# A change to a kernel

A Trainium2 kernel in raw Bass. Each change is traced through the code before it is run; then its result is given, and at the end why.

## The inputs

The reference program's inputs, by name, type and shape:

~~~text
x: float32 [16, 128, 128]
ctx_1024: float32 [16, 128, 128]
L0_xattn_igate_w: float32 [8, 384]
L0_xattn_igate_b: float32 [8]
L0_xattn_fgate_w: float32 [8, 384]
L0_xattn_fgate_b: float32 [8]
L0_xattn_ln_scale: float32 [128]
L0_ffn_k0: bool [256, 512]
L0_ffn_k1: bool [512, 512]
L0_ffn_k2: bool [512, 128]
L0_ffn_s0: float32 []
L0_ffn_s1: float32 []
L0_ffn_s2: float32 []
~~~

## The kernel

This version passes the check below. Parts that the changes do not touch are left out, as marked.

~~~python
from contextlib import ExitStack
import concourse.bass as bass
from concourse import mybir
F32 = mybir.dt.float32
F16 = mybir.dt.float16
BF16 = mybir.dt.bfloat16
U8 = mybir.dt.uint8
ALU = mybir.AluOpType
ACT = mybir.ActivationFunctionType
B, S, D = 16, 128, 128
NH = 8
DH = D // NH
GB = 4
NG = B // GB
FG = 2
NF = B // FG
FFN_LAG = 5
F = 512
FT = F // 128
FU = 2
ACT_HEADS = 2
FB = 3
LAST = 2 * FT // FU
VW = 32
ONE = DH
TOK = FG * S
XR = 3 * GB
LN_EPS = 1e-5
EPS = 1e-6
LOWEST = -3.0e38
DIRECT = GB
QT = 4
QH = NH // QT
NEVER = 1e30
QK_SCALE = 1.0 / DH ** 0.5
X2_SCALE = 2.0 ** 12
W0_SCALE = 2.0 ** -4
W1_SCALE = 2.0 ** -9
OUT_SCALE = 8.0 / (X2_SCALE * W0_SCALE * W1_SCALE)
def ffn_of_slot(n):
    f, r = divmod(n - FFN_LAG, FG)
    early, late = (([(f - 1, 3)], [(f, 0), (f, 1)]), ([(f - 1, LAST)], [(f, 2)]))[r]
    return tuple([(i, m) for i, m in part if 0 <= i < NF] for part in (early, late))
Y, Z = NF - 2, NF - 1
TAIL = [(Y - 2, LAST), (Y - 1, 2), (Y - 1, 3), (Y, 0), (Y, 1), (Y - 1, LAST), (Y, 2), (Z, 0), (Z, 1), (Y, 3), (Z, 2),
        (Y, LAST), (Z, 3), (Z, LAST)]
SUMS = [at for n in range(B) for part in ffn_of_slot(n) for at in part] + TAIL
HIDDEN_SUMS = [at for at in SUMS if at[1] < LAST]
def opens_pair(n):
    return (n - FFN_LAG) % FG == 0 and 0 <= n - FFN_LAG < B
def sums_to(f, m):
    return SUMS.index((f, m)) + 1
def hidden_to(f, m):
    return HIDDEN_SUMS.index((f, m)) + 1
def xattn_ffn(nc, x, ctx_in, igate_w, igate_b, fgate_w, fgate_b, ln_scale, k0, k1, k2, s0, s1, s2, running_max, out):
    with ExitStack() as stack:
        def sb(name, shape, dt=F32):
            return stack.enter_context(nc.sbuf_tensor(name, shape, dt))
        def ps(name, shape, dt=F32):
            return stack.enter_context(nc.psum_tensor(name, shape, dt))
        def sem(name):
            return stack.enter_context(nc.semaphore(name))
# ... lines 63 to 73 left out
        s_in = sb("s_in", [128, 3])
        s_work = sb("s_work", [128, 8])
        k0_in = sb("k0_in", [128, 2, F], U8)
        k1_in = sb("k1_in", [128, FT, F], U8)
        k2_in = sb("k2_in", [128, FT, D], U8)
        w0 = sb("w0", [128, F], F16)
        w1 = sb("w1", [128, FT, F], F16)
        w2 = sb("w2", [128, FT, D], F16)
        xs = sb("xs", [128, B, D])
        cs_in = sb("cs_in", [128, B, D])
# ... lines 84 to 109 left out
        x1 = sb("x1", [128, XR, D])
# ... lines 111 to 117 left out
        h1 = sb("h1", [128, 2, FT, 2, TOK], F16)
        h2 = sb("h2", [128, 2, FT, 2, TOK], F16)
        outb = sb("outb", [128, 2, FG, D])
        pS = ps("pS", [128, QT, 4, S])
        pO = ps("pO", [128, 4, S])
        pF = [ps(f"pF{i}", [128, 2, TOK], F32) for i in range(FB)]
# ... lines 124 to 165 left out
        o_turned = sem("o_turned")
        o_read = sem("o_read")
        h_stats = sem("h_stats")
        h_centre = sem("h_centre")
        hx_rstd = sem("hx_rstd")
        x_stats = sem("x_stats")
        x1_ready = sem("x1_ready")
        x2_ready = sem("x2_ready")
        x2_high = sem("x2_high")
        x2_low = sem("x2_low")
        x2_turned = sem("x2_turned")
        x2T_ready = sem("x2T_ready")
        ffn_sums = sem("ffn_sums")
        ffn_high = sem("ffn_high")
        ffn_low = sem("ffn_low")
        out_ready = sem("out_ready")
        out_stored = [sem(f"out_stored{p}") for p in range(2)]
        dve_own = sem("dve_own")
        act_own = sem("act_own")
        pool_own = sem("pool_own")
        def group_rows(dram, g):
            return dram[GB * g:GB * (g + 1)].rearrange("b s d -> s b d")
        def ffn_place(f, m):
            if f == Z:
                return pS[:, {0: 1, 1: 2, 2: 3, 3: 0, LAST: 1}[m]].rearrange("p (a h) s -> p a (h s)", h=2)
            return pF[{0: 1, 1: 0, 2: 1, 3: 2, LAST: 2}[m]][:, :]
        def whole(bank):
            return bank[:, :].rearrange("p a (h s) -> p (a h) s", s=S)
        def direct_place(n, h):
            return whole(pF[h // 4])[:, h % 4]
        def turn_place(g, part):
            if g == 1:
                return pS[:, 1 - part]
            return whole(pF[{(0, 1): 1, (0, 0): 2}.get((g, part), 1 - part)])
        def gate_place(g):
            return whole(pF[2])[:, 0:2]
        def am_place(g):
            if g == 0:
                return pO[:, 2:4]
            return whole(pF[2])[:, 2:4]
        def x2_turn(f):
            bank = pS[:, 0, 0:2].rearrange("p h s -> p (h s)") if f == Z else pF[0][:, 0]
            return bank.bitcast(F16).rearrange("p (e t) -> p e t", e=2)
        def hidden(f, m, part):
            tile = FU * m % FT
            return (h1 if m < LAST // 2 else h2)[:, f % 2, tile:tile + FU, part]
        def spread_head(queue, g, h):
            queue.dma_start(q_heads[DH * h:DH * (h + 1), g % 2, :, h % QH],
                            qcT[DH * h:DH * (h + 1), g % 3, :, 0]).then_inc(heads_spread[g % 2], 16)
        def store(sp, f):
            sp.wait_ge(out_ready, f + 1)
            sp.dma_start(out[FG * f:FG * (f + 1)].rearrange("b s d -> s b d"),
                         outb[:, f % 2]).then_inc(out_stored[f % 2], 16)
        block = stack.enter_context(nc.Block())
        @block.sync
        def _(sp):
            def load_x(g):
                sp.dma_start(xs[:, GB * g:GB * (g + 1)], group_rows(x, g)).then_inc(x_loaded[g], 16)
            def load_ctx(g):
                sp.dma_start(cs_in[:, GB * g:GB * (g + 1)], group_rows(ctx_in, g)).then_inc(ctx_loaded[g], 16)
            load_x(0)
            for n, bias in enumerate((igate_b, fgate_b)):
                sp.dma_start(bias_in[:, n:n + 1], bias.rearrange("(h a) -> h a", a=1)).then_inc(gatew_loaded, 16)
            load_x(1)
            load_ctx(1)
            for k_dram, k_in in ((k0, k0_in), (k1, k1_in), (k2, k2_in)):
                sp.dma_start(k_in[:, :, :], k_dram.rearrange("(c p) n -> p c n", p=128)).then_inc(ffnw_loaded, 16)
            load_x(2)
            def spread_heads(g):
                sp.wait_ge(q_heads_cleared[g % 2], 1)
                if g >= 2:
                    sp.wait_ge(scores_ready, 2 * GB * (g - 1))
                sp.wait_ge(turned_out, 2 * (g + 1))
                for h in range(ACT_HEADS if g == 0 else 0, NH):
                    spread_head(sp, g, h)
            spread_heads(0)
            load_x(3)
            load_ctx(2)
            load_ctx(3)
            spread_heads(1)
            for g in range(1, NG):
                p = g % 2
                sp.wait_ge(max_ready, g + 1)
                sp.dma_start(running_max[g], max_row[:, p, :]).then_inc(max_stored, 16)
                sp.wait_ge(max_stored, 16 * g)
                if g >= 3:
                    sp.wait_ge(exp_ready, GB * (g - 2))
                for j in range(GB):
                    sp.dma_start(maxb[:, p, j], running_max[g:g + 1, 32 * j:32 * j + NH].broadcast_to(
                        [128, NH, S])).then_inc(max_spread[p][j], 16)
                if g + 1 < NG:
                    spread_heads(g + 1)
            for f in range(NF):
                store(sp, f)
            for p in range(2):
                sp.wait_ge(out_stored[p], 16 * (NF // 2))
        @block.tensor
        def _(pe):
            def turn(g, part):
                if part == 1:
                    pe.wait_ge(ctx_loaded[g], 16)
                else:
                    pe.wait_ge(xn_ready, GB * (g + 1))
                if g == 2:
                    pe.wait_ge(direct_read, 2 * DIRECT - part)
                if g == 3:
                    pe.wait_ge(turned_out, 2 * g - part)
                for n in range(GB * g, GB * (g + 1)):
                    last = pe.transpose(turn_place(g, part)[:, n % GB], cs_in[:, n] if part == 1 else xn[:, n % (2 * GB)], ident[:, :])
                last.then_inc(turned, 1)
            def gates(g):
                if g == 0:
                    pe.wait_ge(gatew_ready, 1)
                pe.wait_ge(turned_out, 2 * (g + 1))
                if g >= 2:
                    pe.wait_ge(am_taken, g)
                for n in range(2):
                    for part, w in enumerate((wq, wkv)):
                        for j in range(GB):
                            last = pe.matmul(gate_place(g)[32 * j:32 * j + VW, n], w[:, n, :], qcT[:, g % 3, j, part],
                                             start=(part == 0), stop=(part == 1))
                last.then_inc(gates_ready, 1)
            def turn_a(g):
                pe.wait_ge(a_ready, g + 1)
                if g >= 1:
                    pe.wait_ge(am_taken, g)
                pe.transpose(am_place(g)[:, 0], a_row[:, :], ident[:, :]).then_inc(am_turned, 1)
            def turn_m(g):
                pe.wait_ge(m_ready, g + 1)
                if g == 0:
                    pe.wait_ge(aT_ready, 1)
                pe.transpose(am_place(g)[:, 1], m_row[:, :], ident[:, :]).then_inc(am_turned, 1)
            def bar(n, half):
                if n >= 1:
                    pe.wait_ge(direct_read, 2 * (n - 1) + half + 1)
                pe.matmul(whole(pF[half]), ident_b[:, :], above[:, :].unsqueeze(1).broadcast_to([128, 4, S]),
                          start=True, stop=False)
            def spread_max(n, half):
                pe.wait_ge(max_ready, 1)
                rows = slice(32 * n, 32 * (n + 1))
                for h in range(4 * half, 4 * half + 4):
                    last = pe.matmul(direct_place(n, h), ident[rows, 32 * n + h:32 * n + h + 1].broadcast_to([32, 128]),
                                     max_row[rows, 0], start=False, stop=(h % 4 == 3))
                last.then_inc(direct_spread, 1)
            def bar_and_spread(n, half):
                bar(n, half)
                spread_max(n, half)
            def scores(n):
# ... lines 314 to 318 left out
                for q in range(QT):
                    if n >= 1 and q % 2 == 0:
                        pe.wait_ge(c_ready, 2 * (n - 1) + q // 2 + 1)
                    rows = slice(32 * q, 32 * (q + 1))
                    last = pe.matmul(pS[:, q, 0:QH].rearrange("p h s -> p (h s)"), qcT[rows, g % 3, j, 1],
                                     q_heads[rows, g % 2, j].rearrange("p h s -> p (h s)"), start=True, stop=True)
                    if q % 2 == 1:
                        last.then_inc(scores_ready, 1)
            def weigh(n):
                pe.wait_ge(vals_ready, n + 1)
                if n == 0:
                    pe.wait_ge(am_taken, 1)
                else:
                    pe.wait_ge(o_read, n)
                for half in range(2):
                    pe.wait_ge(c_ready, 2 * n + half + 1)
                    for i in range(4):
                        h = 4 * half + i
                        last = pe.matmul(pO[32 * i:32 * i + VW, half], vals[:, n // GB % 2, n % GB, h],
                                         cmat[:, n % 2, h], start=True, stop=True)
                last.then_inc(pv_ready, 1)
            def turn_o(n):
                pe.wait_ge(oT_ready, n + 1)
                for half in range(2):
                    last = pe.transpose(pO[:, 2 + half], oT[:, n % 2, half], ident[:, :])
                last.then_inc(o_turned, 1)
            def turn_x2(f):
                pe.wait_ge(x2_low, FG * (f + 1))
                if f == 0:
                    pe.wait_ge(turned_out, 7)
                elif f == Z:
                    pe.wait_ge(c_ready, 2 * B)
                else:
                    pe.wait_ge(ffn_low, hidden_to(f - 1, 1))
                for j in range(FG):
                    for part in range(2):
                        last = pe.transpose(x2_turn(f)[:, part, S * j:S * (j + 1)], x2p[:, (FG * f + j) % (2 * FG), part],
                                            ident16[:, :])
                last.then_inc(x2_turned, 1)
            def ffn(f, m):
                if m == 0:
                    if f == 0:
                        pe.wait_ge(turned_out, 8)
                    elif f < Z:
                        pe.wait_ge(ffn_low, hidden_to(f - 1, 2))
                if m == 3:
                    if f == 0:
                        pe.wait_ge(am_taken, NG)
                    elif f < Z:
                        pe.wait_ge(out_ready, f)
                bank = ffn_place(f, m)
                if m == LAST:
                    for j in range(FG):
                        for k in range(FT):
                            if j == 0 and k % FU == 0:
                                pe.wait_ge(ffn_low, hidden_to(f, LAST // 2 + (k // FU if f == Z else 1)))
                            for part in range(2):
                                last = pe.matmul(bank[:, 0, D * j:D * (j + 1)], h2[:, f % 2, k, part, S * j:S * (j + 1)],
                                                 w2[:, k], start=(k == 0 and part == 0),
                                                 stop=(k == FT - 1 and part == 1))
                    last.then_inc(ffn_sums, 1)
                    return
                for u in range(FU):
                    tile = (FU * m + u) % FT
                    columns = slice(128 * tile, 128 * (tile + 1))
                    if m < LAST // 2:
                        if m == 0:
                            pe.wait_ge(w02_ready, 2)
                            pe.wait_ge(x2T_ready, f + 1)
                        for part in range(2):
                            last = pe.matmul(bank[:, u], w0[:, columns], x2T[:, f % 2, part],
                                             start=(part == 0), stop=(part == 1))
                    else:
                        pe.wait_ge(w1_ready, 2)
                        for k in range(FT):
                            if u == 0 and k % FU == 0:
                                pe.wait_ge(ffn_low, hidden_to(f, k // FU))
                            for part in range(2):
                                last = pe.matmul(bank[:, u], w1[:, k, columns], h1[:, f % 2, k, part],
                                                 start=(k == 0 and part == 0), stop=(k == FT - 1 and part == 1))
                last.then_inc(ffn_sums, 1)
            def keep_busy(products):
                for _ in range(products):
                    pe.matmul(pS[:, QT - 1, 0], ident[:, :], ident[:, :], start=True, stop=True)
            pe.wait_ge(ident_ready, 1)
            keep_busy(8)
            pe.wait_ge(consts_ready, 1)
            pe.wait_ge(gatew_loaded, 16 * 4)
            for part in range(3):
                last = pe.transpose(pF[0][0:D, 0, 2 * NH * part:2 * NH * (part + 1)], gate_rows[:, D * part:D * (part + 1)],
                                    ident[0:2 * NH, 0:2 * NH])
            for j in range(GB):
                last = pe.matmul(pF[0][32 * j:32 * j + VW, 0, 6 * NH:6 * NH + 2], ident[0:NH, 0:VW], bias_in[:, :], start=True, stop=True)
            last.then_inc(gatew_turned, 1)
            turn(0, 1)
            keep_busy(8)
            turn(0, 0)
# ... lines 416 to 430 left out
            for n in range(B):
# ... lines 432 to 454 left out
                if opens_pair(n):
                    turn_x2((n - FFN_LAG) // FG)
                if n == 5:
                    turn(3, 0)
                for f, m in early:
                    ffn(f, m)
                if 0 <= n - 1 < B:
                    turn_o(n - 1)
                if n in (1, 2):
                    bar_and_spread(n + 1, 1)
                for f, m in late:
                    ffn(f, m)
            weigh(B - 1)
            ffn(Y - 2, LAST)
            turn_o(B - 1)
            ffn(Y - 1, 2)
            turn_x2(Y)
            ffn(Y - 1, 3)
            ffn(Y, 0)
            ffn(Y, 1)
            ffn(Y - 1, LAST)
            ffn(Y, 2)
            turn_x2(Z)
            ffn(Z, 0)
            ffn(Z, 1)
            ffn(Y, 3)
            ffn(Z, 2)
            ffn(Y, LAST)
            ffn(Z, 3)
            ffn(Z, LAST)
        @block.scalar
        def _(act):
            own = [0]
            def step(ins):
                own[0] += 1
                ins.then_inc(act_own, 1)
                act.wait_ge(act_own, own[0])
            def turn_out(g, part):
                act.wait_ge(turned, 2 * g + 2 - part)
                if g == 3:
                    act.wait_ge(scores_ready, 2 * GB)
                act.copy(qcT[:, g % 3, :, part], turn_place(g, part)).then_inc(turned_out, 1)
            def gate_logs(g):
                act.wait_ge(gates_ready, g + 1)
                if g >= 1:
                    act.wait_ge(a_ready, g)
                step(act.activation(f_abs[:, :], gate_place(g)[:, 1], ACT.Abs, bias=gate_b[:, 1:2]))
                act.activation(f_drop[:, :], gate_place(g)[:, 1], ACT.Relu, bias=gate_b[:, 2:3], scale=-1.0)
                step(act.activation(f_exp[:, :], f_abs[:, :], ACT.Exp, scale=-1.0))
                act.activation(f_ln[:, :], f_exp[:, :], ACT.Ln, bias=1.0).then_inc(f_ln_ready, 1)
            def ffn_weights_1(part):
                act.wait_ge(ffns_ready, 1)
                act.wait_ge(ffnw_loaded, 16 * 3)
                rows = slice(2 * part, 2 * part + 2)
                act.activation(w1[:, rows, :], k1_in[:, rows, :], ACT.Identity, bias=s_work[:, 6:7],
                               scale=s_work[:, 5:6]).then_inc(w1_ready, 1)
            def em_row(g):
                return em[:, g % 3].rearrange("p j h -> p (j h)")
            def take_a(g):
                act.wait_ge(am_turned, 1 if g == 0 else 2 * g + 2)
                act.copy(aT[:, g % 3].rearrange("p j h -> p (j h)"), am_place(g)[:, 0]).then_inc(aT_ready, 1)
            def take_m(g):
                act.wait_ge(am_turned, 2 * g + 2)
                if g >= 3:
                    act.wait_ge(o_read, GB * (g - 2))
                act.activation(em_row(g), am_place(g)[:, 1], ACT.Exp, scale=-1.0).then_inc(am_taken, 1)
            def em_guard(g):
                act.wait_ge(am_taken, g + 1)
                act.activation(em_row(g), em_row(g), ACT.Copy, bias=EPS).then_inc(am_ready, 1)
            def decay(n, heads):
# ... lines 525 to 535 left out
                for h in heads:
                    source = direct_place(n, h) if n < DIRECT else maxb[:, g % 2, j, h]
                    last = act.activation(dmat[:, n % 2, h], source, ACT.Exp,
                                          bias=aT[:, g % 3, j, h:h + 1], scale=-1.0)
                if n < DIRECT:
                    last.then_inc(direct_read, 1)
                elif heads[-1] == NH - 1:
                    last.then_inc(exp_ready, 1)
            def take_o(n):
                act.wait_ge(pv_ready, n + 1)
                if n >= 2:
                    act.wait_ge(o_turned, n - 1)
                act.copy(oT[:, n % 2], pO[:, 0:2]).then_inc(oT_ready, 1)
            def take_x2T(f):
                act.wait_ge(x2_turned, f + 1)
                if f >= 2:
                    act.wait_ge(ffn_sums, sums_to(f - 2, LAST // 2 - 1))
                act.copy(x2T[:, f % 2], x2_turn(f)).then_inc(x2T_ready, 1)
            def x2_take_high(n):
                act.wait_ge(x2_ready, n + 1)
                if n >= 2 * FG:
                    act.wait_ge(x2_turned, n // FG - 1)
                act.copy(x2p[:, n % (2 * FG), 0], x2[:, n % 2]).then_inc(x2_high, 1)
            def high(f, m):
                if m == LAST:
                    return
                act.wait_ge(ffn_sums, sums_to(f, m))
                act.activation(hidden(f, m, 0), ffn_place(f, m), ACT.Relu).then_inc(ffn_high, 1)
            act.preload_act_table_set("natural_log_exp_and_others")
            act.dma_start(cs_in[:, 0:GB], group_rows(ctx_in, 0)).then_inc(ctx_loaded[0], 16)
            act.dma_start(gate_rows[0:NH, :], igate_w).then_inc(gatew_loaded, 16)
            act.dma_start(gate_rows[NH:2 * NH, :], fgate_w).then_inc(gatew_loaded, 16)
            act.dma_start(lns[:, :], ln_scale.rearrange("(a d) -> a d", a=1).broadcast_to([128, D])).then_inc(lns_loaded, 16)
            for i, s in enumerate((s0, s1, s2)):
                act.dma_start(s_in[:, i:i + 1], s.rearrange("(a d) -> a d", a=1).broadcast_to([128, 1])).then_inc(ffns_loaded, 16)
            act.wait_ge(consts_ready, 1)
            turn_out(0, 1)
            turn_out(0, 0)
            for h in range(ACT_HEADS):
                if h == 0:
                    act.wait_ge(q_heads_cleared[0], 1)
                    act.wait_ge(turned_out, 2)
                spread_head(act, 0, h)
            gate_logs(0)
# ... lines 580 to 587 left out
            for n in range(B):
                for f, m in ffn_of_slot(n - 1)[1]:
                    high(f, m)
                if n in (4, 6):
                    gate_logs(n // 2)
# ... lines 593 to 600 left out
                if opens_pair(n):
                    take_x2T((n - FFN_LAG) // FG)
                if n == 3:
                    turn_out(2, 0)
# ... lines 605 to 614 left out
                for f, m in ffn_of_slot(n)[0]:
                    high(f, m)
                if 0 <= n - 3 < B:
                    x2_take_high(n - 3)
                if n in (1, 2):
                    ffn_weights_1(n - 1)
            high(Y - 1, 0)
            take_o(B - 1)
            high(Y - 1, 1)
            x2_take_high(B - 3)
            high(Y - 1, 2)
            take_x2T(Y)
            x2_take_high(B - 2)
            high(Y - 1, 3)
            high(Y, 0)
            high(Y, 1)
            x2_take_high(B - 1)
            high(Y, 2)
            take_x2T(Z)
            high(Z, 0)
            high(Z, 1)
            high(Y, 3)
            high(Z, 2)
            high(Z, 3)
        @block.vector
        def _(dve):
            own = [0]
            def mark(ins):
                own[0] += 1
                ins.then_inc(dve_own, 1)
                return own[0]
            def step(ins):
                dve.wait_ge(dve_own, mark(ins))
            def q_statistics(n):
                if n >= B:
                    return None
                if n % GB == 0:
                    dve.wait_ge(x_loaded[n // GB], 16)
                return mark(dve.bn_stats(st_q[:, n % GB], xs[:, n]))
            def q_moments(n, stats):
                if n >= B:
                    return
                dve.wait_ge(dve_own, stats)
                if n >= GB:
                    dve.wait_ge(q_rstd, n - GB + 1)
                dve.bn_aggr(mv_q[:, n % GB], st_q[:, n % GB]).then_inc(q_stats, 1)
            def norm_q(n):
                if n >= B:
                    return
                dve.wait_ge(q_rstd, n + 1)
                dve.wait_ge(q_stats, n + 1)
                if n >= 2 * GB and n % GB == 0:
                    dve.wait_ge(turned, 2 * (n // GB - 1))
                dve.tensor_scalar(xn[:, n % (2 * GB)], xs[:, n], mv_q[:, n % GB, 0:1], rs_q[:, n % GB:n % GB + 1],
                                  ALU.subtract, ALU.mult).then_inc(xn_ready, 1)
            def gate_scans(g):
                dve.wait_ge(f_ln_ready, g + 1)
                step(dve.tensor_tensor_scan(cumf[:, :], f_drop[:, :], f_ln[:, :], 0.0, ALU.add, ALU.add))
                if g >= 1:
                    dve.wait_ge(am_turned, 2 * g)
                dve.scalar_tensor_tensor(out=a_row[:, :], in0=gate_place(g)[:, 0], scalar=gate_b[:, 0:1], in1=cumf[:, :],
                                         op0=ALU.add, op1=ALU.add).then_inc(a_ready, 1)
                dve.wait_ge(a_ready, g + 1)
                if g == 2:
# ... lines 679 to 681 left out
                dve.tensor_tensor_scan(max_row[:, g % 2], a_row[:, :], a_row[:, :], LOWEST,
                                       ALU.max, ALU.max).then_inc(max_ready, 1)
                dve.wait_ge(max_ready, g + 1)
                dve.tensor_tensor(m_row[:, :], max_row[:, g % 2], cumf[:, :], ALU.subtract).then_inc(m_ready, 1)
            def make_c(n):
                if n < DIRECT:
                    dve.wait_ge(direct_read, 2 * n + 2)
                else:
                    dve.wait_ge(exp_ready, n - DIRECT + 1)
                if n >= 2:
                    dve.wait_ge(pv_ready, n - 1)
                for half in range(2):
                    part = slice(4 * half, 4 * half + 4)
                    dve.wait_ge(scores_ready, 2 * n + half + 1)
                    dve.scalar_tensor_tensor(out=cmat[:, n % 2, part].rearrange("p (q h) s -> p q (h s)", h=QH),
                                             in0=pS[:, QH * half:QH * half + QH, 0:QH].rearrange("p q h s -> p q (h s)"), scalar=QK_SCALE,
                                             in1=dmat[:, n % 2, part].rearrange("p (q h) s -> p q (h s)", h=QH),
                                             op0=ALU.mult, op1=ALU.mult).then_inc(c_ready, 1)
            def by_head(n):
                return pO[:, 2:4].rearrange("p a (i v) -> p (a i) v", v=VW)
            def normalizer_1(n):
                dve.wait_ge(o_turned, n + 1)
                dve.wait_ge(am_ready, n // GB + 1)
                return mark(dve.scalar_tensor_tensor(out=den[:, n % 2], in0=by_head(n)[:, :, ONE], scalar=EPS,
                                                     in1=em[:, n // GB % 3, n % GB, 0:NH],
                                                     op0=ALU.subtract, op1=ALU.max, reverse0=True))
            def normalizer_2(n, before):
                dve.wait_ge(dve_own, before)
                return mark(dve.scalar_tensor_tensor(out=den[:, n % 2], in0=by_head(n)[:, :, ONE], scalar=EPS,
                                                     in1=den[:, n % 2], op0=ALU.add, op1=ALU.max))
            def normalizer_3(n, before):
                dve.wait_ge(dve_own, before)
                return mark(dve.reciprocal(den[:, n % 2], den[:, n % 2]))
            def head_out(n, before):
                dve.wait_ge(dve_own, before)
                dve.tensor_tensor(hatt[:, n % 2].rearrange("p (h d) -> p h d", d=DH), by_head(n)[:, :, 0:DH],
                                  den[:, n % 2].unsqueeze(2).broadcast_to([128, NH, DH]), ALU.mult).then_inc(o_read, 1)
            def h_statistics(n):
                dve.wait_ge(o_read, n + 1)
                return mark(dve.bn_stats(st_h[:, n % 2], hatt[:, n % 2]))
            def h_moments(n, before):
                dve.wait_ge(dve_own, before)
                dve.bn_aggr(mv_hx[:, n % 2, 0], st_h[:, n % 2]).then_inc(h_stats, 1)
            def h_centred(n):
                if n == 0:
                    dve.wait_ge(lns_ready, 1)
                dve.wait_ge(h_stats, n + 1)
                dve.scalar_tensor_tensor(out=hsc[:, n % 2], in0=hatt[:, n % 2], scalar=mv_hx[:, n % 2, 0, 0:1],
                                         in1=lns[:, :], op0=ALU.subtract, op1=ALU.mult).then_inc(h_centre, 1)
            def residual(n):
                if not 0 <= n < B:
                    return
                if n >= XR and n % FG == 0:
                    dve.wait_ge(out_ready, (n - XR) // FG + 1)
                dve.wait_ge(h_centre, n + 1)
                dve.wait_ge(hx_rstd, n + 1)
                dve.scalar_tensor_tensor(out=x1[:, n % XR], in0=hsc[:, n % 2], scalar=rs_hx[:, n % 2, 0:1],
                                         in1=xs[:, n], op0=ALU.mult, op1=ALU.add).then_inc(x1_ready, 1)
            def x_statistics(n):
                dve.wait_ge(x1_ready, n + 1)
                return mark(dve.bn_stats(st_x[:, n % 2], x1[:, n % XR]))
            def x_moments(n, before):
                dve.wait_ge(dve_own, before)
                dve.bn_aggr(mv_hx[:, (n + 1) % 2, 1], st_x[:, n % 2]).then_inc(x_stats, 1)
            def norm_x(n):
                if not 0 <= n < B:
                    return
                e = n % 2
                dve.wait_ge(hx_rstd, n + 2)
                dve.wait_ge(x_stats, n + 1)
                if n >= 2:
                    dve.wait_ge(x2_low, n - 1)
                dve.tensor_scalar(x2[:, e], x1[:, n % XR], mv_hx[:, 1 - e, 1, 0:1], rs_hx[:, 1 - e, 1:2],
                                  ALU.subtract, ALU.mult).then_inc(x2_ready, 1)
            def low(f, m):
                if m == LAST:
                    dve.wait_ge(ffn_sums, sums_to(f, m))
                    if f >= 2:
                        dve.wait_ge(out_stored[f % 2], 16 * (f // 2))
                    dve.scalar_tensor_tensor(out=outb[:, f % 2].rearrange("p j d -> p (j d)"), in0=ffn_place(f, m)[:, 0],
                                             scalar=s_work[:, 7:8],
                                             in1=x1[:, FG * f % XR:FG * f % XR + FG].rearrange("p j d -> p (j d)"),
                                             op0=ALU.mult, op1=ALU.add).then_inc(out_ready, 1)
                    return
                dve.wait_ge(ffn_high, hidden_to(f, m))
                dve.scalar_tensor_tensor(out=hidden(f, m, 1), in0=ffn_place(f, m), scalar=0.0, in1=hidden(f, m, 0),
                                         op0=ALU.max, op1=ALU.subtract).then_inc(ffn_low, 1)
            def ffn_weights_0_2():
                dve.wait_ge(ffnw_loaded, 16 * 3)
                step(dve.tensor_tensor(w0[:, :], k0_in[:, 0], k0_in[:, 1], ALU.subtract))
                dve.wait_ge(ffns_ready, 1)
                dve.tensor_scalar(w0[:, :], w0[:, :], s_work[:, 4:5], None, ALU.mult).then_inc(w02_ready, 1)
                dve.tensor_scalar(w2[:, :, :], k2_in[:, :, :], 2.0, 1.0, ALU.mult, ALU.subtract).then_inc(w02_ready, 1)
            def gate_cols(part):
                return pF[0][0:D, 0, 2 * NH * part:2 * NH * (part + 1)].rearrange("p (n h) -> p n h", n=2)
            dve.memset(q_heads[:, 0], 0.0).then_inc(q_heads_cleared[0], 1)
            step(dve.memset(wq[:, :, :], 0.0))
            dve.memset(wkv[:, :, :], 0.0).then_inc(cleared, 1)
            dve.wait_ge(cleared, 1)
            def q_group(g):
                at = q_statistics(GB * g)
                for n in range(GB * g, GB * (g + 1)):
                    after = q_statistics(n + 1) if n + 1 < GB * (g + 1) else None
                    q_moments(n, at)
                    at = after
            def norm_group(g):
                for n in range(GB * g, GB * (g + 1)):
                    norm_q(n)
            q_group(0)
            norm_group(0)
            dve.wait_ge(gatew_turned, 1)
            step(dve.tensor_copy(gate_b[:, 0:2], pF[0][:, 0, 6 * NH:6 * NH + 2]))
            step(dve.tensor_scalar(gate_b[:, 2:3], pF[0][:, 0, 6 * NH + 1:6 * NH + 2], -1.0, None, ALU.mult))
            step(dve.tensor_copy(wq[:, :, 0:NH], gate_cols(0)))
            step(dve.tensor_copy(wkv[:, :, 0:NH], gate_cols(1)))
            dve.tensor_tensor(wkv[:, :, 0:NH], gate_cols(2), wkv[:, :, 0:NH], ALU.add).then_inc(gatew_ready, 1)
            q_group(1)
            norm_group(1)
# ... lines 800 to 802 left out
            for n in range(B):
# ... lines 804 to 806 left out
                for f, m in before:
                    low(f, m)
                if n < B:
                    make_c(n)
# ... lines 811 to 820 left out
                if behind:
                    at = normalizer_2(n - 1, at)
                residual(n - 2)
                if behind:
                    at = normalizer_3(n - 1, at)
                norm_x(n - 3)
                if behind:
                    head_out(n - 1, at)
                if 0 <= n - 2 < B:
                    x_at = x_statistics(n - 2)
                if behind:
                    at = h_statistics(n - 1)
                q_moments(n + 3 * GB, q_at)
                if 0 <= n - 2 < B:
                    x_moments(n - 2, x_at)
                if behind:
                    h_moments(n - 1, at)
                for f, m in early:
                    low(f, m)
                if behind:
                    h_centred(n - 1)
            low(Y - 1, 0)
            at = normalizer_1(B - 1)
            residual(B - 2)
            at = normalizer_2(B - 1, at)
            norm_x(B - 3)
            at = normalizer_3(B - 1, at)
            x_at = x_statistics(B - 2)
            head_out(B - 1, at)
            at = h_statistics(B - 1)
            x_moments(B - 2, x_at)
            low(Y - 1, 1)
            h_moments(B - 1, at)
            low(Y - 2, LAST)
            h_centred(B - 1)
            low(Y - 1, 2)
            residual(B - 1)
            x_at = x_statistics(B - 1)
            norm_x(B - 2)
            x_moments(B - 1, x_at)
            low(Y - 1, 3)
            low(Y, 0)
            low(Y, 1)
            norm_x(B - 1)
            low(Y - 1, LAST)
            low(Y, 2)
            low(Z, 0)
            low(Z, 1)
            low(Y, 3)
            low(Z, 2)
            low(Y, LAST)
            low(Z, 3)
            low(Z, LAST)
        @block.gpsimd
        def _(pool):
            own = [0]
            def step(ins):
                own[0] += 1
                ins.then_inc(pool_own, 1)
                pool.wait_ge(pool_own, own[0])
            def rstd(dst, var, work, scale):
                step(pool.tensor_scalar(work, var, LN_EPS, scale, ALU.add, ALU.mult))
                return pool.tensor_tensor(dst, work, minus_half[:, :].broadcast_to(list(dst.shape)), ALU.pow)
            def q_scale(n, count=1):
                if n >= B:
                    return
                e = n % GB
                pool.wait_ge(q_stats, n + count)
                if n >= GB:
                    pool.wait_ge(xn_ready, n + count - GB)
                step(pool.tensor_scalar(ve_q[:, e:e + count], mv_q[:, e:e + count, 1], LN_EPS, None, ALU.add))
                pool.tensor_tensor(rs_q[:, e:e + count], ve_q[:, e:e + count],
                                   minus_half[:, :].broadcast_to([128, count]), ALU.pow).then_inc(q_rstd, count)
            def take_values(n):
                if n >= B:
                    return
                g, j = divmod(n, GB)
                if j == 0:
                    pool.wait_ge(ctx_loaded[g], 16)
                if n >= 2 * GB:
                    pool.wait_ge(pv_ready, n - 2 * GB + 1)
                pool.tensor_copy(vals[:, g % 2, j, :, 0:DH], cs_in[:, n].rearrange("p (h d) -> p h d", d=DH)).then_inc(vals_ready, 1)
            def mask(n):
                if not DIRECT <= n < B:
                    return
                g, j = divmod(n, GB)
                pool.wait_ge(max_spread[g % 2][j], 16 * ((g + 1) // 2))
                for h in range(0, NH, QH):
                    part = maxb[:, g % 2, j, h:h + QH]
                    last = pool.affine_select(out=part, in_=part, compare_op=ALU.is_ge, fill=NEVER,
                                              base=0, pattern=[[0, QH], [1, S]], channel_multiplier=-1)
                last.then_inc(masked, 1)
            def hx_scale(n):
                e = n % 2
                parts = slice(0 if n < B else 1, 1 if n == 0 else 2)
                if n < B:
                    pool.wait_ge(h_stats, n + 1)
                if n >= 1:
                    pool.wait_ge(x_stats, n)
                if 2 <= n < B + 2:
                    pool.wait_ge(x1_ready, n - 1)
                if n >= 3:
                    pool.wait_ge(x2_ready, n - 2)
                rstd(rs_hx[:, e, parts], mv_hx[:, e, parts, 1], ve_hx[:, e, parts], X2_SCALE ** -2).then_inc(hx_rstd, 1)
            def x2_take_low(n):
                pool.wait_ge(x2_high, n + 1)
                pool.tensor_tensor(x2p[:, n % (2 * FG), 1], x2[:, n % 2], x2p[:, n % (2 * FG), 0], ALU.subtract).then_inc(x2_low, 1)
            def ffn_scalars():
                pool.wait_ge(ffns_loaded, 16 * 3)
                step(pool.tensor_scalar(s_work[:, 0:2], s_in[:, 0:2], 0.0, 2.0, ALU.is_ge, ALU.mult))
                step(pool.tensor_scalar(s_work[:, 0:2], s_work[:, 0:2], 1.0, None, ALU.subtract))
                step(pool.tensor_tensor(s_work[:, 2:4], s_work[:, 0:2], s_in[:, 0:2], ALU.mult))
                step(pool.tensor_scalar(s_work[:, 4:5], s_work[:, 0:1], W0_SCALE, None, ALU.mult))
                step(pool.tensor_scalar(s_work[:, 5:6], s_work[:, 1:2], 2.0 * W1_SCALE, None, ALU.mult))
                step(pool.tensor_scalar(s_work[:, 6:7], s_work[:, 1:2], -W1_SCALE, None, ALU.mult))
                step(pool.tensor_tensor(s_work[:, 7:8], s_work[:, 2:3], s_work[:, 3:4], ALU.mult))
                step(pool.tensor_tensor(s_work[:, 7:8], s_work[:, 7:8], s_in[:, 2:3], ALU.mult))
                pool.tensor_scalar(s_work[:, 7:8], s_work[:, 7:8], OUT_SCALE, None, ALU.mult).then_inc(ffns_ready, 1)
            step(pool.memset(minus_half[:, :], -0.5))
            step(pool.memset(ident[:, :], 0.0))
# ... lines 941 to 958 left out
            pool.wait_ge(lns_loaded, 16)
            pool.tensor_scalar(lns[:, :], lns[:, :], 1.0 / X2_SCALE, None, ALU.mult).then_inc(lns_ready, 1)
            for n in range(B + 3):
                mask(n + 2)
# ... lines 963 to 970 left out
_INS = ['x', 'ctx_1024', 'L0_xattn_igate_w', 'L0_xattn_igate_b', 'L0_xattn_fgate_w', 'L0_xattn_fgate_b',
        'L0_xattn_ln_scale', 'L0_ffn_k0', 'L0_ffn_k1', 'L0_ffn_k2', 'L0_ffn_s0', 'L0_ffn_s1', 'L0_ffn_s2']
def kernel(**inputs):
# ... lines 974 to 978 left out
    for name in _INS:
        a = np.ascontiguousarray(inputs[name])
        arrays[f"in_{name}"] = a
        args.append(nc.dram_tensor(f"in_{name}", a.shape, mybir.dt.from_np(a.dtype), kind="ExternalInput").ap())
    running_max = nc.dram_tensor("running_max", [NG, 128, S], F32, kind="Internal").ap()
    out = nc.dram_tensor("out", [B, S, D], F32, kind="ExternalOutput").ap()
# ... lines 985 to 988 left out
~~~

## The check

Each version is built for the chip and then run in the instruction-level simulator with its race detector on. The run must end, and the outputs must be finite and agree with the reference within bounds. A version can fail by a data race, a semaphore race, a deadlock, NaN or inf, wrong values, a read of memory that it has not written, or a refusal by the build. The simulator fills memory that was never written with NaN and refuses most reads of bytes that still belong to an earlier tile. The race detector takes semaphore waits and drains, with what follows from them, as order. Queue order serves between TensorE's matmuls and transposes, except in the row-tile case below; on another engine it does not order a compute instruction's write after an earlier compute instruction's read, whatever the distance. It also counts as data races, when nothing orders them, two engines on one PSUM bank and 32-partition quadrant, reads included; two matmuls from different row tiles of one tiling mode into one bank and quadrant; and two Pool instructions in which different Q7 cores both read or both write the same 16 partitions, the cores being counted from each operand's start partition. A wait on an engine's compute instruction covers its earlier compute instructions. Most reads of SBUF or PSUM bytes last written under another tensor's name are refused, padding included.

## Change 1, to the kernel above

~~~diff
--- before.py
+++ after.py
@@ -42,8 +42,7 @@
     early, late = (([(f - 1, 3)], [(f, 0), (f, 1)]), ([(f - 1, LAST)], [(f, 2)]))[r]
     return tuple([(i, m) for i, m in part if 0 <= i < NF] for part in (early, late))
 Y, Z = NF - 2, NF - 1
-TAIL = [(Y - 2, LAST), (Y - 1, 2), (Y - 1, 3), (Y, 0), (Y, 1), (Y - 1, LAST), (Y, 2), (Z, 0), (Z, 1), (Y, 3), (Z, 2),
-        (Y, LAST), (Z, 3), (Z, LAST)]
+TAIL = [(Y - 2, LAST), (Y - 1, 2), (Y - 1, 3), (Y, 0), (Y, 1), (Y - 1, LAST), (Y, 2), (Y, 3), (Z, 0), (Z, 1), (Y, LAST), (Z, 2)]
 SUMS = [at for n in range(B) for part in ffn_of_slot(n) for at in part] + TAIL
 HIDDEN_SUMS = [at for at in SUMS if at[1] < LAST]
 def opens_pair(n):
@@ -178,6 +177,9 @@
         ffn_sums = sem("ffn_sums")
         ffn_high = sem("ffn_high")
         ffn_low = sem("ffn_low")
+        last_sums = sem("last_sums")
+        last_high_ready = sem("last_high_ready")
+        last_low_ready = sem("last_low_ready")
         out_ready = sem("out_ready")
         out_stored = [sem(f"out_stored{p}") for p in range(2)]
         dve_own = sem("dve_own")
@@ -187,7 +189,7 @@
             return dram[GB * g:GB * (g + 1)].rearrange("b s d -> s b d")
         def ffn_place(f, m):
             if f == Z:
-                return pS[:, {0: 1, 1: 2, 2: 3, 3: 0, LAST: 1}[m]].rearrange("p (a h) s -> p a (h s)", h=2)
+                return pS[:, m + 1].rearrange("p (a h) s -> p a (h s)", h=2)
             return pF[{0: 1, 1: 0, 2: 1, 3: 2, LAST: 2}[m]][:, :]
         def whole(bank):
             return bank[:, :].rearrange("p a (h s) -> p (a h) s", s=S)
@@ -203,6 +205,10 @@
             if g == 0:
                 return pO[:, 2:4]
             return whole(pF[2])[:, 2:4]
+        def last_place(u):
+            return (pS[:, 0, 0:2].rearrange("p h s -> p (h s)"), pF[0][:, 0])[u]
+        def last_sums_place(j):
+            return (pS[:, 1, 0], pF[1][:, 0, 0:D])[j]
         def x2_turn(f):
             bank = pS[:, 0, 0:2].rearrange("p h s -> p (h s)") if f == Z else pF[0][:, 0]
             return bank.bitcast(F16).rearrange("p (e t) -> p e t", e=2)
@@ -255,10 +261,13 @@
                         [128, NH, S])).then_inc(max_spread[p][j], 16)
                 if g + 1 < NG:
                     spread_heads(g + 1)
-            for f in range(NF):
+            for f in range(Z):
                 store(sp, f)
+            for j in range(FG):
+                sp.wait_ge(out_ready, NF + j)
+                sp.dma_start(out[FG * Z + j], outb[:, Z % 2, j]).then_inc(out_stored[Z % 2], 16)
             for p in range(2):
-                sp.wait_ge(out_stored[p], 16 * (NF // 2))
+                sp.wait_ge(out_stored[p], 16 * (NF // 2 + p * (FG - 1)))
         @block.tensor
         def _(pe):
             def turn(g, part):
@@ -370,8 +379,8 @@
                 if m == LAST:
                     for j in range(FG):
                         for k in range(FT):
-                            if j == 0 and k % FU == 0:
-                                pe.wait_ge(ffn_low, hidden_to(f, LAST // 2 + (k // FU if f == Z else 1)))
+                            if j == 0 and k == 0:
+                                pe.wait_ge(ffn_low, hidden_to(f, LAST - 1))
                             for part in range(2):
                                 last = pe.matmul(bank[:, 0, D * j:D * (j + 1)], h2[:, f % 2, k, part, S * j:S * (j + 1)],
                                                  w2[:, k], start=(k == 0 and part == 0),
@@ -397,6 +406,28 @@
                                 last = pe.matmul(bank[:, u], w1[:, k, columns], h1[:, f % 2, k, part],
                                                  start=(k == 0 and part == 0), stop=(k == FT - 1 and part == 1))
                 last.then_inc(ffn_sums, 1)
+            def last_hidden():
+                for u in range(FU):
+                    tile = FU + u
+                    if u == 0:
+                        pe.wait_ge(x2T_ready, NF)
+                    for k in range(FT):
+                        for part in range(2):
+                            last = pe.matmul(last_place(u), w1[:, k, 128 * tile:128 * (tile + 1)], h1[:, Z % 2, k, part],
+                                             start=(k == 0 and part == 0), stop=(k == FT - 1 and part == 1))
+                    last.then_inc(last_sums, 1)
+            def last_out():
+                for k in range(FT):
+                    if k == 0:
+                        pe.wait_ge(ffn_low, hidden_to(Z, FU))
+                    if k >= FU:
+                        pe.wait_ge(last_low_ready, k - FU + 1)
+                    for j in range(FG):
+                        for part in range(2):
+                            last = pe.matmul(last_sums_place(j), h2[:, Z % 2, k, part, S * j:S * (j + 1)], w2[:, k],
+                                             start=(k == 0 and part == 0), stop=(k == FT - 1 and part == 1))
+                        if k == FT - 1:
+                            last.then_inc(last_sums, 1)
             def keep_busy(products):
                 for _ in range(products):
                     pe.matmul(pS[:, QT - 1, 0], ident[:, :], ident[:, :], start=True, stop=True)
@@ -475,13 +506,13 @@
             ffn(Y - 1, LAST)
             ffn(Y, 2)
             turn_x2(Z)
+            ffn(Y, 3)
             ffn(Z, 0)
             ffn(Z, 1)
-            ffn(Y, 3)
+            ffn(Y, LAST)
             ffn(Z, 2)
-            ffn(Y, LAST)
-            ffn(Z, 3)
-            ffn(Z, LAST)
+            last_hidden()
+            last_out()
         @block.scalar
         def _(act):
             own = [0]
@@ -561,6 +592,9 @@
                     return
                 act.wait_ge(ffn_sums, sums_to(f, m))
                 act.activation(hidden(f, m, 0), ffn_place(f, m), ACT.Relu).then_inc(ffn_high, 1)
+            def last_high(u):
+                act.wait_ge(last_sums, u + 1)
+                act.activation(h2[:, Z % 2, FU + u, 0], last_place(u), ACT.Relu).then_inc(last_high_ready, 1)
             act.preload_act_table_set("natural_log_exp_and_others")
             act.dma_start(cs_in[:, 0:GB], group_rows(ctx_in, 0)).then_inc(ctx_loaded[0], 16)
             act.dma_start(gate_rows[0:NH, :], igate_w).then_inc(gatew_loaded, 16)
@@ -631,11 +665,12 @@
             x2_take_high(B - 1)
             high(Y, 2)
             take_x2T(Z)
+            high(Y, 3)
             high(Z, 0)
             high(Z, 1)
-            high(Y, 3)
             high(Z, 2)
-            high(Z, 3)
+            last_high(0)
+            last_high(1)
         @block.vector
         def _(dve):
             own = [0]
@@ -766,6 +801,16 @@
                 dve.wait_ge(ffn_high, hidden_to(f, m))
                 dve.scalar_tensor_tensor(out=hidden(f, m, 1), in0=ffn_place(f, m), scalar=0.0, in1=hidden(f, m, 0),
                                          op0=ALU.max, op1=ALU.subtract).then_inc(ffn_low, 1)
+            def last_low(u):
+                dve.wait_ge(last_high_ready, u + 1)
+                dve.scalar_tensor_tensor(out=h2[:, Z % 2, FU + u, 1], in0=last_place(u), scalar=0.0, in1=h2[:, Z % 2, FU + u, 0],
+                                         op0=ALU.max, op1=ALU.subtract).then_inc(last_low_ready, 1)
+            def last_out(j):
+                dve.wait_ge(last_sums, FU + j + 1)
+                if j == 0:
+                    dve.wait_ge(out_stored[Z % 2], 16 * (Z // 2))
+                dve.scalar_tensor_tensor(out=outb[:, Z % 2, j], in0=last_sums_place(j), scalar=s_work[:, 7:8],
+                                         in1=x1[:, (FG * Z + j) % XR], op0=ALU.mult, op1=ALU.add).then_inc(out_ready, 1)
             def ffn_weights_0_2():
                 dve.wait_ge(ffnw_loaded, 16 * 3)
                 step(dve.tensor_tensor(w0[:, :], k0_in[:, 0], k0_in[:, 1], ALU.subtract))
@@ -840,37 +885,39 @@
                 if behind:
                     h_centred(n - 1)
             low(Y - 1, 0)
+            residual(B - 2)
+            low(Y - 1, 1)
+            norm_x(B - 3)
             at = normalizer_1(B - 1)
-            residual(B - 2)
+            x_at = x_statistics(B - 2)
             at = normalizer_2(B - 1, at)
-            norm_x(B - 3)
+            low(Y - 2, LAST)
             at = normalizer_3(B - 1, at)
-            x_at = x_statistics(B - 2)
+            x_moments(B - 2, x_at)
             head_out(B - 1, at)
             at = h_statistics(B - 1)
-            x_moments(B - 2, x_at)
-            low(Y - 1, 1)
             h_moments(B - 1, at)
-            low(Y - 2, LAST)
             h_centred(B - 1)
             low(Y - 1, 2)
+            norm_x(B - 2)
             residual(B - 1)
             x_at = x_statistics(B - 1)
-            norm_x(B - 2)
             x_moments(B - 1, x_at)
             low(Y - 1, 3)
             low(Y, 0)
+            norm_x(B - 1)
             low(Y, 1)
-            norm_x(B - 1)
             low(Y - 1, LAST)
             low(Y, 2)
+            low(Y, 3)
             low(Z, 0)
             low(Z, 1)
-            low(Y, 3)
+            low(Y, LAST)
             low(Z, 2)
-            low(Y, LAST)
-            low(Z, 3)
-            low(Z, LAST)
+            last_low(0)
+            last_low(1)
+            last_out(0)
+            last_out(1)
         @block.gpsimd
         def _(pool):
             own = [0]
~~~

### Trace

1. The diff, in order.
 - TAIL loses (Z,3) and (Z,LAST); (Y,3) moves before (Z,0), and (Y,LAST) before (Z,2).
 - Three semaphores are added: last_sums, last_high_ready, last_low_ready.
 - ffn_place(Z,m) becomes pS bank m+1.
 - last_place: pS bank 0 and pF[0]. last_sums_place: pS bank 1 and pF[1].
 - SP stores pair Z as two DMAs; the final wait on parity 1 grows.
 - PE: the LAST wait is simplified; last_hidden and last_out are added; the tail is reordered.
 - ACT: last_high is added; high(Y,3) moves earlier.
 - DVE: last_low and last_out(j) are added; the tail is reordered (residual, norm_x, statistics, normalizers, low).
 Constants: NF=8, Y=6, Z=7, FT=4, FU=2, LAST=4.

2. Do the counted semaphores still match their lists? Slot n=15 gives f=5, r=0: early (4,3), late (5,0),(5,1). TAIL is then (4,L),(5,2),(5,3),(6,0),(6,1),(5,L),(6,2),(6,3),(7,0),(7,1),(6,L),(7,2).
 - PE issues exactly that order, with the turns between.
 - ACT highs: 5,0; 5,1; 5,2; 5,3; 6,0; 6,1; 6,2; 6,3; 7,0; 7,1; 7,2.
 - DVE lows follow the same hidden order.
 No printed call asks for `hidden_to(Z, 3)` or `sums_to(Z, LAST)`, so `.index` does not fail there. The counts agree.

3. The simplified wait: LAST now runs in ffn only for f<Z. The old expression gave `hidden_to(f, 2 + 1)`; the new `hidden_to(f, LAST - 1)` is also index 3. For (Y,LAST) it covers low(Y,3), the last reader of pF[2].

4. ffn(Y,3) is earlier. It writes pF[2], last used by (5,LAST). It waits `out_ready` >= 6, which low(5,LAST) supplies. On DVE that low follows low(6,1) and needs only ffn(5,LAST), already issued by PE, and the store of pair 3. No cycle.

5. Banks for Z. ffn(Z,0), (Z,1), (Z,2) use pS banks 1, 2, 3. turn_x2(Z) waits `c_ready` 32, so every printed read of pS in make_c is finished. The bank 0 transpose is read by take_x2T(Z); `x2T_ready` >= NF = 8 precedes last_hidden u=0 into bank 0.

6. Is pF[0] free for last_hidden u=1? Its last user is ffn(Y,1), read by high(Y,1) and low(Y,1). ffn(Y,2) waited `ffn_low` up to hidden_to(Y,1) at k=2, and low waits for high. PE's later matmuls are behind that wait. Its h1[1] operands need low(Z,0) and low(Z,1); ffn(Z,2) waits for both at k=0 and k=2.

7. last_out on PE. k=0 waits hidden_to(Z,2), so low(Z,0), the last reader of pS bank 1, and low(Y,2), the last reader of pF[1], are done. Tiles h2[1,0:2] are complete too. k=2 waits last_low_ready 1 (tile 2), k=3 waits 2 (tile 3). The two j groups interleave, and the Trainium skill's PSUM page says a starting matmul clears bits over its whole bank on the quadrants written. Here j=0 is in pS bank 1 and j=1 in pF[1], different banks, so neither start destroys the other's sum.

8. last_sums: u=0 gives 1, u=1 gives 2, then k=3 gives 3 after j=0 and 4 after j=1. ACT waits 1 and 2; DVE waits FU+j+1 = 3 and 4. Only PE increments. While DVE reads pS bank 1 for j=0, PE may still write pF[1], another bank. While ACT reads pS bank 0, PE writes pF[0]. last_low(u) waits for last_high(u), so ACT and DVE do not meet in one bank.

9. Could last_high overwrite live h2? h2[1,2:4] was read by ffn(5,LAST), issued before the last_sums increments; a wait on an engine's compute instruction covers its earlier compute instructions. DVE inherits that through last_high_ready. Shapes: last_place is [128,256] in fp32, h2[:,1,2+u,part] is [128,256], and each DVE instruction has one PSUM input.

10. Output. out_ready reaches 7 after low(6,LAST), then 8 and 9. SP waits 8 and 9. DVE waits out_stored[1] >= 16*3 = 48 before outb[:,1]: pairs 1, 3, 5. The two new DMAs bring it to 80, and SP waits 16*(4+1) = 80; parity 0 waits 64 for pairs 0, 2, 4, 6. Both DMAs share a semaphore, which the skill's DMA page warns about for intermediate counts, but only the full total is waited on. The 48 wait precedes out_ready 8, hence both new DMAs. outb slices 0 and 1 are disjoint, so the j=1 write does not touch what the j=0 DMA reads.
 x1 slots 14%12=2 and 15%12=3 come from residual(14) and (15); x_statistics(15) waited x1_ready 16.

11. DVE reorder, deadlock question.
 - residual(14) needs h_centre 15 and hx_rstd 15, fed by work of slot 15.
 - low(5,1) needs high(5,1), behind take_o(15), hence weigh(15): c_ready 32 and o_read 15, both before the tail.
 - norm_x(13) needs x_stats 14, hx_rstd 15, x2_low 12.
 - normalizer_1(15) needs turn_o(15), behind ffn(4,LAST) only.
 - low(4,LAST) needs a sum already issued and a store.
 - norm_x(14) needs hx_rstd 16, whose hx_scale(15) takes h_stats 16 and x_stats 15, both now earlier, and x2_ready 13.
 - norm_x(15) needs hx_rstd 17: x_stats 16 and x2_ready 14.
 The Pool loop's call order is left out. norm_x(14) preceded x_moments(15) before too, and still does, so no new demand on Pool appears there. Moving norm_x(14) before residual(15) postpones only x1_ready 16, which hx_scale(16) does not require (15).

12. DVE reorder, hazards. x_moments(14) overwrites mv_hx[:,1,1], read by norm_x(12); its wait on x_statistics(14) covers that earlier read. x_moments(15) overwrites mv_hx[:,0,1], read by norm_x(13) and hx_scale(14): x_statistics(15) and hx_rstd 15 cover them. hx_scale(16) writes rs_hx[:,0,1] after x2_ready 14, norm_x(13)'s read. norm_x(14) reads index 1, untouched by x_moments(15). The normalizer chain waits the right marks: x_statistics(14) merely takes the next count between 1 and 2. head_out(15) waits normalizer_3's mark, though low(4,LAST) and x_moments stand between.

13. Weighing. Every new access has an ordering line and no wait lacks its producer. The riskiest new access is the pF[1] accumulation in last_out, closed by `pe.wait_ge(ffn_low, hidden_to(Z, FU))`; next is the tail reorder around the unseen Pool loop, whose printed demands are still met. The forecast is a pass.

Verdict before the run: it passes the check (chance of passing: 91 in 100).

### Result

The version passed the check. It also gave the right result on a Trainium2 chip.

## Why change 1 passed

A near version failed with a data race:

~~~text
RaceCondition: Single-core race (core 0)
WRITE(h2) without proper synchronization with prior op READ(h2) which is PE instruction #862, but this WRITE is only synchronized with PE instructions through #845.
Prior Instruction I-1302 :  PE Matmult out=[dt.float32@pS_set+512:[[2048, 128], [1, 128]]] in=[dt.float16@w2_set:[[512, 128], [1, 128]], dt.float16@h2_set+2048:[[4096, 128], [1, 128]]] start_tensor_calc=True stop_tensor_calc=False tile_size=(128, 128) tile_position=(0, 0) 
[cut]
~~~

From that version to this one:

~~~diff
--- before.py
+++ after.py
@@ -419,4 +419,6 @@
             def last_out():
                 for k in range(FT):
+                    if k == 0:
+                        pe.wait_ge(ffn_low, hidden_to(Z, FU))
                     if k >= FU:
                         pe.wait_ge(last_low_ready, k - FU + 1)
~~~

The place where the change could most easily break is the first read of pair Z's `h2` tiles in `last_out`. Tiles 0 and 1 are written by `high(Z, 2)` and `low(Z, 2)`. PE issues only the 16 matmuls of `last_hidden` between `ffn(Z, 2)` and `last_out`, and `last_low_ready` is first waited on at k=2. What keeps k=0 and k=1 right is `pe.wait_ge(ffn_low, hidden_to(Z, FU))`, since `low(Z, 2)` itself waits for `high(Z, 2)`.

The near version differs only by lacking that wait. The matmul in its message writes `pS_set+512`, which is bank 1, with `start_tensor_calc=True`. It reads `h2_set+2048` (parity 1, tile 0, part 0) and `w2_set` at offset 0, so it is the first matmul of `last_out`.

The write is synchronised only through #845. 845 + 16 = 861 makes #862 that matmul and #845 the end of `ffn(Z, 2)`. The writer is not named; it is likely `high(Z, 2)`, which writes exactly that part after waiting for that sum.

The deciding rule comes from the code and the message: a consumer on another engine needs a wait that covers the producer of its operand, directly or through another engine's wait, and a wait on `ffn(Z, 2)` orders the write after that product, not before the later read. The near version on a chip: not run.

The trace in hindsight. The forecast was right, and step 7 decided it: "Tiles h2[1,0:2] are complete too".

Step 13 is false in naming "the pF[1] accumulation" as the access that rests on this wait. `ffn(Z, 2)` had already waited `hidden_to(Z, 0)`, which lies beyond `low(Y, 2)`. The access at stake is the read of `h2` tiles 0 and 1.

Step 11: "which hx_scale(16) does not require (15)". Its direct wait is 15, but it also waits `x_stats` 16, which follows `x_statistics(15)` and so `x1_ready` 16. Harmless.

Step 12: "though low(4,LAST) and x_moments stand between". `low(Y - 2, LAST)` comes before `normalizer_3`; only `x_moments` stands between.

Step 11 rested on the left-out Pool loop; the pass settles that doubt about deadlock.

To carry over. When a specialised tail replaces a general matmul routine, list for each k who writes that operand tile and find a wait that covers that producer before the first read, including the k values below the new semaphore's range. Waits that free the PSUM banks do not show that the operands are ready.
